# A change to a kernel

A Trainium2 kernel in raw Bass. Each change is traced through the code before it is run; then its result is given, and at the end why.

## The inputs

The reference program's inputs, by name, type and shape:

~~~text
x: float32 [4, 256, 48, 48]
L0_conv_w1: float32 [128, 256, 7, 7]
L0_conv_b1: float32 [128]
L0_conv_w2: float32 [49, 128, 1, 1]
L0_conv_b2: float32 [49]
L0_conv_bn_gamma: float32 [49]
L0_conv_bn_beta: float32 [49]
L0_conv_bn_mean: float32 [49]
L0_conv_bn_var: float32 [49]
L0_ffn_Wr: float32 [256, 8]
L0_ffn_br: float32 [8]
L0_ffn_W1: float32 [8, 256, 512]
L0_ffn_b1: float32 [8, 512]
L0_ffn_W2: float32 [8, 512, 256]
L0_ffn_b2: float32 [8, 256]
L0_ffn_gamma: float32 [256]
L0_ffn_beta: float32 [256]
~~~

## The kernel

This version passes the check below. Parts that the changes do not touch are left out, as marked.

~~~python
from contextlib import ExitStack
import concourse.bass as bass
from concourse import mybir
from concourse.bass import ds
ALU = mybir.AluOpType
ACT = mybir.ActivationFunctionType
F32 = mybir.dt.float32
F32R = mybir.dt.float32r
F16 = mybir.dt.float16
U32 = mybir.dt.uint32
I32 = mybir.dt.int32
AX = mybir.AxisListType
P = 128
B, C, HH, WW = 4, 256, 48, 48
KS = 7
TAPS = KS * KS
SIDE = HH // 2
# ... lines 18 to 21 left out
CC = C // P
CMID = 128
TR = 4
TT = TR * SIDE
NT = SIDE // TR
PAIRS = IMGS // 2
POINTS = [1.0, -1.0, 2.0, -2.0, -0.5, 0.0]
NP = len(POINTS) + 1
UNITS = 2 * NP - 1
QT = SIDE // 4
VT = QT + 1
CW = 32
HALF = 2 * SIDE * QT
ATT_SCALE = 1024.0
EPAD = 66
# ... lines 37 to 40 left out
W_SLOTS = 4
UV_STEPS, UP_STEPS = 7, 4
Y_STEPS = 14
# ... lines 44 to 46 left out
def point_norm(k):
    if k == NP - 1:
        return 1.0
    d = 1.0
    for j, b in enumerate(POINTS):
        if j != k:
            d *= POINTS[k] - b
    return 1.0 / d
class Steps:
    def __init__(self, eng, sem, run, per, first=0):
        self.eng, self.sem, self.base, self.n = eng, sem, run * per, first
    def did(self, ins):
        self.n += 1
        ins.then_inc(self.sem, 1)
# ... lines 61 to 70 left out
def is_first(q):
    return isinstance(q, int) and q == 0
# ... lines 73 to 81 left out
def conv_phase(nc, xt, w1p, b1, w2, b2, bn_gamma, bn_beta, bn_mean, bn_var, ident_d, xn_d, attn_d):
    PIECES = CC * KS
    PADS = 4 + 2 + 3 + W_SLOTS
    with ExitStack() as ctx:
# ... lines 86 to 91 left out
        U = sb("U", [P, 2, UNITS, PIECES, CMID], F16)
        VR = SIDE + KS - 1
        V = sb("V", [P, 2, 2, NP, CC, 2, VR * VT], F16)
# ... lines 95 to 99 left out
        work = sb("work", [P, WORK], F32)
# ... lines 101 to 119 left out
        mxp = sb("mxp", [P, PIECES], F32)
        sg = sb("sg", [P, 6], F32)
        pM = ps("pM", [P, 4, 512])
        pX = ps("pX", [P, 2, 512])
        pL = ps("pL", [P, 512])
# ... lines 125 to 128 left out
        w_seen = sem("w_seen")
        wmax_ready = sem("wmax_ready")
# ... lines 131 to 133 left out
        up_step = sem("up_step")
        t_free = sem("t_free")
# ... lines 136 to 143 left out
        xT_used = sem("xT_used")
        v_step = sem("v_step")
        vhi_ready = sem("vhi_ready")
        vlo_ready = sem("vlo_ready")
        m_ready = sem("m_ready")
        m_copied = sem("m_copied")
        y_step = sem("y_step")
# ... lines 151 to 156 left out
        alo_ready = sem("alo_ready")
        w_loaded = [sem(f"w_loaded{s}") for s in range(W_SLOTS)]
# ... lines 159 to 167 left out
        def is_last(q):
            return isinstance(q, int) and q == PAIRS - 1
        wst = [V[:, 1, s // 2].rearrange("p k c i n -> p (k c i n)").bitcast(F32)[
            :, (s % 2) * 8 * CMID:(s % 2 + 1) * 8 * CMID] for s in range(W_SLOTS)]
        TU = UNITS - 3
        Tu = work[:, 0:2 * TU * CMID].rearrange("p (s u n) -> p s u n", s=2, n=CMID)
        Au = sd[:, :, :].rearrange("p k n -> p (k n)")[:, 0:8 * CMID].rearrange("p (k g n) -> p k g n", k=4, g=2)
        def taps_of(sl):
            return wst[sl].rearrange("p (g j n) -> p j g n", g=2, j=4)
        def piece_loop(eng, body):
            with eng.Fori(0, PIECES // W_SLOTS) as j:
                body(j * W_SLOTS, j, W_SLOTS)
            body(PIECES // W_SLOTS * W_SLOTS, PIECES // W_SLOTS, PIECES % W_SLOTS)
        def w_turns(sl):
            return PIECES // W_SLOTS + (sl < PIECES % W_SLOTS)
# ... lines 183 to 188 stand in the diff
        @block.sync
        def _(sp):
            sp.dma_start(w2s[:, :], w2).then_inc(par_loaded, 16)
            for k, v in enumerate((b2, bn_gamma, bn_beta, bn_mean, bn_var)):
                sp.dma_start(bnp[:, k:k + 1], v).then_inc(par_loaded, 16)
            sp.dma_start(b1s[:, :], b1).then_inc(par_loaded, 16)
            sp.dma_start(ident[:, :], ident_d).then_inc(par_loaded, 16)
            for i in range(2):
                sp.sem_inc(at_stored[i], 16)
            sp.sem_inc(t_free, 2)
            def load_x(q, i):
                if not is_first(q):
                    sp.wait_ge(xn_stored[i], 16 * q)
                    sp.wait_ge(xT_ready, 8 * q - 4 + 4 * i)
                src = xt[ds((2 * q + i) * PIX, PIX), :].rearrange("(t p) c -> p t c", p=TT)
                sp.dma_start(xa[:, i, :, :], src).then_inc(x_loaded[i], 16)
            def store_xn(q, i):
                sp.wait_ge(ln_step, (q + 1) * LN_STEPS - (1 - i) * NT)
                dst = xn_d[ds((2 * q + i) * PIX, PIX), :].rearrange("(t p) c -> p t c", p=TT)
                sp.dma_start(dst, xa[:, i, :, :]).then_inc(xn_stored[i], 16)
            def store_attn(q, i):
                sp.wait_ge(alo_ready, 4 * q + 2 * i + 2)
                sp.dma_start(attn_d[:, :, ds((2 * q + i) * PIX, PIX)],
                             aTs[:, i, :, :]).then_inc(at_stored[i], 16)
            load_x(0, 0)
            load_x(0, 1)
            def load_w(k, sl):
                sp.dma_start(wst[sl][:, 0:KS * CMID],
                             w1p[ds(k, 1), :, :].rearrange("a p n -> (a p) n")).then_inc(w_loaded[sl], 16)
            def load_sweep(used, value):
                for k in range(W_SLOTS):
                    load_w(k, k)
                def group(j, pieces):
                    for sl in range(pieces):
                        sp.wait_ge(used, W_SLOTS * j + sl + value)
                        load_w(W_SLOTS * j + sl, sl)
                with sp.Fori(1, PIECES // W_SLOTS) as j:
# ... lines 226 to 239 stand in the diff
                    if not (isinstance(q, int) and q >= PAIRS - 2):
                        for i in range(2):
                            load_x(q + 2, i)
                if not is_first(q):
                    for i in range(2):
                        store_attn(q - 1, i)
            body(0)
            with sp.Fori(1, PAIRS - 2) as q:
# ... lines 248 to 256 left out
        def _(pool):
            def zero_pads(par, zeroed):
                for part in range(2):
                    v = V[:, par, part].rearrange("p k c i n -> p (k c i) n")
                    nc.gpsimd.memset(v[:, :, 0:3 * VT], 0.0).then_inc(zeroed, 1)
                    nc.gpsimd.memset(v[:, :, (VR - 3) * VT:VR * VT], 0.0).then_inc(zeroed, 1)
# ... lines 263 to 265 left out
            nc.gpsimd.memset(c[:, :, 3 + SIDE:CW], 0.0).then_inc(pads_zeroed, 1)
# ... lines 267 to 269 left out
            for sl in range(W_SLOTS):
                nc.gpsimd.memset(wst[sl][:, KS * CMID:(KS + 1) * CMID], 0.0).then_inc(pads_zeroed, 1)
# ... lines 272 to 279 left out
            pool.wait_ge(wmax_ready, 1)
            nc.gpsimd.partition_all_reduce(sg[:, 1:2], sg[:, 0:1], P,
                                           bass.bass_isa.ReduceOp.max).then_inc(wmax_all, 1)
            add, sub = ALU.add, ALU.subtract
            def points_one(first, j, pieces):
                for sl in range(pieces):
                    s = Steps(pool, up_step, first + sl, UP_STEPS)
                    g = taps_of(sl)
                    pool.wait_ge(w_loaded[sl], 16 * (j + w_turns(sl) + 1))
                    pool.wait_ge(t_free, first + sl + 1)
                    s.did(nc.gpsimd.tensor_tensor(Au[:, 0], g[:, 0], g[:, 2], add))
                    s.did(nc.gpsimd.tensor_tensor(Au[:, 1], g[:, 1], g[:, 3], add))
                    s.settle()
                    s.did(nc.gpsimd.tensor_tensor(Tu[:, sl % 2, 0:2], Au[:, 0], Au[:, 1], add))
                    s.did(nc.gpsimd.tensor_tensor(Tu[:, sl % 2, 2:4], Au[:, 0], Au[:, 1], sub))
                    s.settle()
            piece_loop(pool, points_one)
            pool.wait_ge(t_free, PIECES + 2)
            zero_pads(1, odd_zeroed)
            with pool.Fori(1, PAIRS) as q:
                rsqrt(q, 0)
                rsqrt(q, 1)
        @block.scalar
        def _(act):
            act.wait_ge(pads_zeroed, PADS)
            act.wait_ge(par_loaded, 16 * 8)
            act.wait_ge(w2_turned, 2)
            nc.scalar.copy(w2T[:, :], pL[:, 0:TAPS]).then_inc(w2_ready, 1)
            nc.scalar.copy(brow[:, :, :], pL[0:1, None, P:P + TAPS].broadcast_to([1, NT, TAPS])
                           ).then_inc(w2_ready, 1)
            def plain(q, i, c):
                for h in range(2):
                    act.wait_ge(xT_ready, 8 * q + 4 * i + 2 * c + h + 1)
                    if not is_first(q):
                        act.wait_ge(v_step, (4 * q - 4 + 2 * i + c) * V_STEPS + V_READ)
                    nc.scalar.copy(
                        ch[:, i, c, h * (SIDE // 2):(h + 1) * (SIDE // 2), 3:3 + SIDE],
                        pX[:, h, 0:3 * TT].rearrange("p (r w) -> p r w", w=SIDE)
                    ).then_inc(xT_used, 1)
            def v_high(q, par, i, c):
                act.wait_ge(v_step, (4 * q + 2 * i + c + 1) * V_STEPS)
                if not (isinstance(q, int) and q < 2):
                    act.wait_ge(m_ready, NP * (q - 1))
                nc.scalar.copy(V[:, par, 0, :, c, i, 3 * VT:(3 + SIDE) * VT], vtile(work)
                               ).then_inc(vhi_ready, 1)
            def copy_m(q, k):
                act.wait_ge(m_ready, NP * q + 2 * k + 1)
                if not is_first(q):
                    act.wait_ge(y_step, (q - 1) * Y_STEPS + 2 * k + 2)
                nc.scalar.activation(msb[:, k, :], pM[:, 2 * k, 0:HALF], ACT.Copy,
                                     scale=point_norm(2 * k)).then_inc(m_copied, 1)
            def relu(q):
                act.wait_ge(y_step, (q + 1) * Y_STEPS)
                after(act, logits_ready, 2 * q)
                for r in range(4):
                    ins = nc.scalar.activation(k1[:, :].rearrange("p (n r) -> p r n", r=4)[:, r, :],
                                               ydata[:, r * HALF:(r + 1) * HALF], ACT.Relu,
                                               bias=b1s[:, 0:1], scale=sg[:, 4:5])
                ins.then_inc(k1_ready, 1)
            def exp(q, i):
                act.wait_ge(sm_step, q * SM_STEPS + i * SM_STEPS // 2 + 3)
                nc.scalar.activation(E[:, i, 0:NT * TAPS], E[:, i, 0:NT * TAPS], ACT.Exp).then_inc(exp_ready, 1)
            def a_high(q):
                for i in range(2):
                    act.wait_ge(at_stored[i], 16 * (q + 1))
                    for h in range(2):
# ... lines 346 to 355 stand in the diff
                    k = first + sl
                    g, hi = taps_of(sl), U[:, 0, :, ds(k, 1), :].rearrange("p u a n -> p u (a n)")
                    act.wait_ge(up_step, (k + 1) * UP_STEPS)
                    act.wait_ge(uv_step, (k + 1) * UV_STEPS)
                    nc.scalar.activation(hi[:, 0:TU], Tu[:, sl % 2], ACT.Copy, scale=sg[:, 3:4])
                    nc.scalar.activation(hi[:, TU:TU + 2], g[:, 0], ACT.Copy, scale=sg[:, 3:4])
                    nc.scalar.activation(hi[:, TU + 2:], g[:, 3, 0:1], ACT.Copy,
                                         scale=sg[:, 3:4]).then_inc(uhi_ready, 1)
# ... lines 364 to 377 stand in the diff
                copy_m(q, 1)
# ... lines 379 to 387 stand in the diff
                exp(PAIRS - 1, i)
            a_high(PAIRS - 1)
        @block.vector
        def _(dve):
            tt, stt = nc.vector.tensor_tensor, nc.vector.scalar_tensor_tensor
            Et = E[:, :, 0:NT * TAPS].rearrange("p i (t k) -> p i t k", k=TAPS)
            def ln(q):
# ... lines 395 to 412 left out
            E1 = work[:, 0:SIDE * CW].rearrange("p (r w) -> p r w", w=CW)
            o += SIDE * CW
            S = work[:, o:o + SIDE * 28].rearrange("p (r w) -> p r w", w=28)
            o += SIDE * 28
            Ux = work[:, o:o + SIDE * 14].rearrange("p (w r t) -> p w r t", r=SIDE, w=2)
            o += SIDE * 14
            Sd = work[:, o:o + SIDE * 14].rearrange("p (r t w) -> p r t w", r=SIDE, w=2)
            T = vtile(work).rearrange("p k (r t) -> p k r t", t=VT)
            S4 = S.rearrange("p r (t w) -> p r t w", w=4)
            E4 = E1.rearrange("p r (t w) -> p r t w", w=4)
            def v_head(q, i, c):
                s = Steps(dve, v_step, 4 * q + 2 * i + c, V_STEPS)
                D = ch[:, i, c, :, :]
                D2 = D.rearrange("p r (t w) -> p r t w", w=2)
                s.settle()
                dve.wait_ge(xT_used, 8 * q + 4 * i + 2 * c + 2)
                s.did(stt(E1[:, :, 0:30], D[:, :, 0:30], 0.5, D[:, :, 1:31], ALU.mult, ALU.add))
                s.did(stt(Sd.rearrange("p r t w -> p r (t w)"), D2[:, :, 0:14, 1], -4.0,
                          D2[:, :, 1:15, 1], ALU.mult, ALU.add))
                s.at(V_READ)
                s.settle()
                s.did(stt(S, E1[:, :, 0:28], -4.0, E1[:, :, 2:30], ALU.mult, ALU.add))
                s.did(tt(Ux[:, 0], E4[:, :, 0:VT, 3], E4[:, :, 0:VT, 1], ALU.subtract))
                s.did(tt(Ux[:, 1], E4[:, :, 1:VT + 1, 0], E4[:, :, 0:VT, 2], ALU.subtract))
                s.at(V_HEAD)
            def v_data(q, i, c):
                s = Steps(dve, v_step, 4 * q + 2 * i + c, V_STEPS, V_HEAD)
                s.settle()
                s.did(tt(T[:, 0], S4[:, :, :, 2], S4[:, :, :, 1], ALU.add))
                s.did(tt(T[:, 1], S4[:, :, :, 2], S4[:, :, :, 1], ALU.subtract))
                s.did(stt(T[:, 2], Ux[:, 0], 2.0, Ux[:, 1], ALU.mult, ALU.add))
                s.did(stt(T[:, 3], Ux[:, 0], -2.0, Ux[:, 1], ALU.mult, ALU.add))
                s.did(tt(T[:, 4], Sd[:, :, :, 1], Sd[:, :, :, 0], ALU.subtract))
                s.did(tt(T[:, 5], S4[:, :, :, 2], S4[:, :, :, 0], ALU.subtract))
                s.did(tt(T[:, 6], S4[:, :, :, 3], S4[:, :, :, 1], ALU.subtract))
                s.at(V_STEPS)
            def v_low(q, par, i, c):
                r = 4 * q + 2 * i + c
                dve.wait_ge(vhi_ready, r + 1)
                rows = slice(3 * VT, (3 + SIDE) * VT)
                tt(V[:, par, 1, :, c, i, rows], vtile(work), V[:, par, 0, :, c, i, rows],
                   ALU.subtract).then_inc(vlo_ready, 1)
                dve.wait_ge(vlo_ready, r + 1)
            y = [ydata[:, r * HALF:(r + 1) * HALF] for r in range(4)]
            def y_points(q, k):
                s = Steps(dve, y_step, q, Y_STEPS, 2 * k)
                dve.wait_ge(m_copied, 2 * q + k + 1)
                dve.wait_ge(m_ready, NP * q + 2 * k + 2)
                m = pM[:, 2 * k + 1, 0:HALF]
                norm = point_norm(2 * k + 1)
                s.did(stt(sd[:, 2 * k, :], m, norm, msb[:, k, :], ALU.mult, ALU.add))
                s.did(stt(sd[:, 2 * k + 1, :], m, -norm, msb[:, k, :], ALU.mult, ALU.add))
            def y_mid(q):
                s = Steps(dve, y_step, q, Y_STEPS, 4)
                s.settle()
                after(dve, k1_ready, q)
                s.did(tt(y[0], sd[:, 0, :], sd[:, 2, :], ALU.add))
                s.did(stt(y[1], sd[:, 3, :], 2.0, sd[:, 1, :], ALU.mult, ALU.add))
                s.did(stt(y[2], sd[:, 2, :], 4.0, sd[:, 0, :], ALU.mult, ALU.add))
                s.did(stt(y[3], sd[:, 3, :], 8.0, sd[:, 1, :], ALU.mult, ALU.add))
# ... lines 473 to 486 stand in the diff
                L = pL[0:TT, 0:NT * TAPS].rearrange("p (t k) -> p t k", t=NT)
                dve.wait_ge(logits_ready, 2 * q + i + 1)
                s.did(nc.vector.tensor_reduce(mx[:, i, :], L, AX.X, ALU.max))
                s.settle()
                s.did(nc.vector.tensor_scalar(mx[:, i, :], mx[:, i, :], 0.0, None, ALU.max))
                s.settle()
                s.did(stt(Et[:, i], L, 0.0, mx[:, i, :, None].broadcast_to([TT, NT, TAPS]),
                          ALU.max, ALU.subtract))
            def normalise(q, i):
                s = Steps(dve, sm_step, q, SM_STEPS, i * SM_STEPS // 2 + 3)
                dve.wait_ge(exp_ready, 2 * q + i + 1)
                s.did(nc.vector.tensor_reduce(sm[:, i, :], Et[:, i], AX.X, ALU.add))
                s.settle()
                s.did(nc.vector.reciprocal(sm[:, i, :], sm[:, i, :]))
                s.settle()
                s.did(nc.vector.tensor_scalar(sm[:, i, :], sm[:, i, :], ATT_SCALE, None, ALU.mult))
                s.settle()
                s.did(tt(Et[:, i], Et[:, i], sm[:, i, :, None].broadcast_to([TT, NT, TAPS]), ALU.mult))
            def a_low(q):
                for i in range(2):
                    for h in range(2):
                        dve.wait_ge(ahi_ready, 4 * q + 2 * i + h + 1)
                        cols = slice(h * 3 * TT, (h + 1) * 3 * TT)
                        tt(aTs[:, i, 1, cols], a_bank(i, h)[0:TAPS, 0:3 * TT], aTs[:, i, 0, cols],
                           ALU.subtract).then_inc(alo_ready, 1)
            dve.wait_ge(par_loaded, 16 * 8)
            s = Steps(dve, bn_step, 0, BN_STEPS)
            s.did(nc.vector.tensor_scalar(bnp[:, 5:6], bnp[:, 4:5], 1e-5, None, ALU.add))
            s.did(tt(bnp[:, 0:1], bnp[:, 0:1], bnp[:, 3:4], ALU.subtract))
            dve.wait_ge(bn_rstd, 1)
            s.did(tt(bnp[:, 7:8], bnp[:, 6:7], bnp[:, 1:2], ALU.mult))
            s.settle()
# ... lines 519 to 541 stand in the diff
            s.settle()
            s.did(nc.vector.tensor_scalar(sg[:, 2:3].bitcast(U32), sg[:, 1:2].bitcast(U32), 0x7F800000, None,
                                          ALU.bitwise_and))
            s.settle()
            s.did(nc.vector.tensor_scalar(sg[:, 4:5], sg[:, 2:3], 2.0 ** -10, None, ALU.mult))
            s.settle()
            s.did(nc.vector.reciprocal(sg[:, 3:4], sg[:, 4:5]))
            s.settle()
            s.at(SIG_STEPS)
            def u_points(k, j, sl):
# ... lines 552 to 555 left out
                dve.wait_ge(w_loaded[sl], 16 * (j + w_turns(sl) + 1))
                dve.wait_ge(t_free, k + 1)
                s.did(stt(A2, g[:, 2], 4.0, g[:, 0], ALU.mult, ALU.add))
                s.did(stt(A3, g[:, 3], 4.0, g[:, 1], ALU.mult, ALU.add))
                s.did(stt(pt(4), g[:, 3], -0.5, g[:, 2], ALU.mult, ALU.add))
                s.settle()
                s.did(stt(pt(2), A3, 2.0, A2, ALU.mult, ALU.add))
                s.did(stt(pt(3), A3, -2.0, A2, ALU.mult, ALU.add))
                s.did(stt(pt(4), pt(4), -0.5, g[:, 1], ALU.mult, ALU.add))
                s.settle()
                s.did(stt(pt(4), pt(4), -0.5, g[:, 0], ALU.mult, ALU.add))
                s.at(UV_STEPS)
                s.settle()
            def u_low(k, sl):
                g = taps_of(sl)
                hi = U[:, 0, :, ds(k, 1), :].rearrange("p u a n -> p u (a n)")
                lo = U[:, 1, :, ds(k, 1), :].rearrange("p u a n -> p u (a n)")
                dve.wait_ge(uhi_ready, k + 1)
                stt(lo[:, TU:TU + 2], g[:, 0], sg[:, 3:4], hi[:, TU:TU + 2], ALU.mult, ALU.subtract)
                stt(lo[:, TU + 2:], g[:, 3, 0:1], sg[:, 3:4], hi[:, TU + 2:], ALU.mult, ALU.subtract)
                stt(lo[:, 0:TU], Tu[:, sl % 2], sg[:, 3:4], hi[:, 0:TU], ALU.mult,
                    ALU.subtract).then_inc(t_free, 1)
            def u_pieces(first, j, pieces):
                for sl in range(pieces):
                    u_points(first + sl, j, sl)
                    if sl > 0:
                        u_low(first + sl - 1, sl - 1)
                u_low(first + pieces - 1, pieces - 1)
# ... lines 584 to 589 stand in the diff
                    v_data(q + 1, 0, 0)
# ... lines 591 to 620 stand in the diff
            for i in range(2):
                shift_logits(q, i)
                normalise(q, i)
            a_low(q)
        @block.tensor
        def _(pe):
            pe.wait_ge(par_loaded, 16 * 8)
            pe.wait_ge(bn_step, BN_STEPS)
            nc.tensor.transpose(pL[:, 0:TAPS], w2s[:, :], ident[0:TAPS, 0:TAPS]).then_inc(w2_turned, 1)
            nc.tensor.transpose(pL[0:1, P:P + TAPS], bnp[:, 0:1], ident[0:TAPS, 0:TAPS]).then_inc(w2_turned, 1)
            def turn_x(q, i, c):
                pe.wait_ge(ln_step, (q + 1) * LN_STEPS - (1 - i) * NT)
                for h in range(2):
                    if not (is_first(q) and i == 0 and c == 0):
                        pe.wait_ge(xT_used, 8 * q + 4 * i + 2 * c + h - 1)
                    for t in range(3):
                        last = nc.tensor.transpose(pX[:, h, t * TT:(t + 1) * TT],
                                                   xa[:, i, 3 * h + t, c * P:(c + 1) * P], ident[0:TT, 0:TT])
                    last.then_inc(xT_ready, 1)
            def conv(q, par, k):
                if k == 0:
                    pe.wait_ge(vlo_ready, 4 * (q + 1))
                if k < 3:
                    after(pe, y_step, q * Y_STEPS - (2, 1, 0)[k])
                elif k == 4:
                    pe.wait_ge(m_copied, 2 * q + 1)
                elif k == 5:
                    pe.wait_ge(y_step, q * Y_STEPS + 2)
                elif k == 6:
                    pe.wait_ge(m_copied, 2 * q + 2)
                work_list = [(g, ky, c, a, b) for g in range(2) if 2 * k + g < UNITS
                             for ky in range(KS) for c in range(CC) for a, b in ((0, 0), (0, 1), (1, 0))]
                for n, (g, ky, c, a, b) in enumerate(work_list):
                    v = V[:, par, b, k, c].rearrange("p i (r t) -> p i r t", t=VT)
                    last = nc.tensor.matmul(pM[:, k % 4, 0:HALF], U[:, a, 2 * k + g, c * KS + ky, :],
                                            v[:, :, ky:ky + SIDE, g:g + QT],
                                            start=(n == 0), stop=(n == len(work_list) - 1))
                last.then_inc(m_ready, 1)
            def logits(q, i):
                if i == 0:
                    pe.wait_ge(k1_ready, q + 1)
                if i == 1:
                    pe.wait_ge(sm_step, q * SM_STEPS + 3)
                L = pL[0:TT, 0:NT * TAPS]
                nc.tensor.matmul(L, ones[:, :], brow[:, :, :].rearrange("p t k -> p (t k)"),
                                 start=True, stop=False)
                for t in range(NT):
                    last = nc.tensor.matmul(L[:, t * TAPS:(t + 1) * TAPS],
                                            k1[:, (i * NT + t) * TT:(i * NT + t + 1) * TT], w2T[:, :],
                                            start=False, stop=(t == NT - 1))
                last.then_inc(logits_ready, 1)
            def turn_a(q, turned):
                for i in range(2):
                    pe.wait_ge(sm_step, q * SM_STEPS + (SM_STEPS // 2 + 3, SM_STEPS)[i])
                    if i == 1:
                        pe.wait_ge(xT_used, 8 * turned)
                    for h in range(2):
                        for t in range(3):
                            last = nc.tensor.transpose(a_bank(i, h)[0:EPAD, t * TT:(t + 1) * TT],
                                                       E[:, i, (3 * h + t) * TAPS:(3 * h + t) * TAPS + EPAD],
                                                       ident[0:TT, 0:TT])
                        last.then_inc(aT_ready, 1)
            for i in range(2):
# ... lines 684 to 696 stand in the diff
                if not is_last(q):
                    turn_x(q + 1, 1, 0)
# ... lines 699 to 713 stand in the diff
            turn_a(PAIRS - 1, PAIRS)
BLK = 3
R = KS // 2
EDGE = [w for w in range(SIDE) if w < R or w >= SIDE - R]
G0 = TT + SIDE * (TR - 1 - R - 1) + (SIDE - 1 - R)
GW = G0 + SIDE * (R - 1) + R + TT + TT
HHS = [(d, h) for d in (-1, 0, 1) for h in range(TR) if (d, h) not in ((-1, TR - 1), (1, 0))]
BI = IMGS // B
GROUPS = 2
GI = IMGS // GROUPS
BT = GI * NT
SLOT = 4
SBANKS = OBANKS = 4
SPREAD_BANKS = SIDE // SLOT
T_SUMS = 3
T_STEPS = T_SUMS + 2 * NT + 2
def spread_table():
    import numpy as np
    g = np.zeros((TAPS, len(EDGE) + 1, GW), np.float16)
    for v, w in enumerate([SIDE // 2] + EDGE):
        for ki in range(KS):
            for kj in range(KS):
                if 0 <= w + kj - R < SIDE:
                    g[ki * KS + kj, v, SIDE * ki + kj + G0] = 1
    return g
def attend_phase(nc, xt, xn_d, attn_d, spread_d, t_d, tn_d, mean):
    with ExitStack() as ctx:
# ... lines 741 to 749 left out
        X = sb("X", [TT, 2, NT, 2, C], F16)
# ... lines 751 to 761 left out
        pS = ctx.enter_context(nc.psum_tensor("pS", [P, SBANKS, 512], F32))
# ... lines 763 to 787 left out
        def _(sp):
# ... lines 789 to 794 left out
            def load_x(n):
                if n >= 2:
                    sp.wait_ge(t_step, (n - 2) * T_STEPS + T_SUMS)
                src = xt[n * PIX:(n + 1) * PIX, :].rearrange("(t p) c -> p t c", p=TT)
                sp.dma_start(xr[:, n % 2], src).then_inc(xr_loaded[n % 2], 16)
# ... lines 800 to 817 left out
        def _(pool):
            nc.gpsimd.memset(A[:, 0, :, (TR - 1) * SIDE:TR * SIDE], 0.0).then_inc(a_zeroed, 1)
            nc.gpsimd.memset(A[:, 2, :, 0:SIDE], 0.0).then_inc(a_zeroed, 1)
# ... lines 821 to 856 left out
        def _(act):
            def x_high(n):
# ... lines 859 to 861 left out
                nc.scalar.copy(X[:, n % 2, :, 0, :], xn[:, n % 2]).then_inc(xhi_ready, 1)
            def normalise(n):
                act.wait_ge(rstd_step, 2 * (n + 1))
                if n >= 2:
                    act.wait_ge(tn_stored[n % 2], 16 * (n // 2))
                    act.wait_ge(acc_step, n - 1)
                for t in range(NT):
                    last = nc.scalar.activation(tn[:, n % 2, t, :], ts_[:, n % 2, t, :], ACT.Identity,
                                                bias=shift[:, n % 2, t:t + 1],
                                                scale=rstd[:, n % 2, t:t + 1])
                last.then_inc(tn_ready, 1)
# ... lines 873 to 941 left out
        def _(pe):
            pe.wait_ge(g_loaded, 16)
            def spread_taps(g):
                pe.wait_ge(at_loaded, 16 * (g + 1))
                a = aT[:, :, :].rearrange("p a (n i) -> p (a n) i", i=TT)
                for u, (d, h, k) in enumerate(ITEMS):
                    after(pe, a_by_dve if u % 2 else a_by_act, (NU * g + u - SBANKS) // 2 + 1)
                    for w in range(k * SLOT, (k + 1) * SLOT):
# ... lines 950 to 952 left out
                        last = nc.tensor.matmul(pS[0:TT, u % SBANKS, o:o + 2 * BT],
                                                G[:, v, at:at + TT], a[:, :, h * SIDE + w],
                                                start=True, stop=True)
                    last.then_inc(spread, 1)
                pe.wait_ge(a_by_act, (NU // 2) * (g + 1))
                pe.wait_ge(a_by_dve, (NU // 2) * (g + 1))
            def attend(n):
                pe.wait_ge(xlo_ready, n + 1)
                for u in range(3):
# ... lines 962 to 964 left out
                    for t in (2 * u, 2 * u + 1):
                        terms = [(d, a, x) for d in (-1, 0, 1) if 0 <= t + d < NT
                                 for a, x in ((0, 0), (0, 1), (1, 0))]
                        for k, (d, a, x) in enumerate(terms):
                            last = nc.tensor.matmul(
# ... lines 970 to 972 left out
                    last.then_inc(o_ready, 1)
            def sum_tokens(b):
                for c in range(CC):
                    at = SUM_COLS + c * B + b
                    for t in range(NT):
                        last = nc.tensor.matmul(pS[:, 0, at:at + 1], acc[:, b, t, c * P:(c + 1) * P],
# ... lines 979 to 993 left out
CT = 3
CN = CT * P
# ... lines 996 to 1000 left out
def ffn_phase(nc, mean, t_d, tn_d, wr, br, ew1, eb1, ew2, eb2, gamma, beta, ident_d, out):
    with ExitStack() as ctx:
# ... lines 1003 to 1046 left out
        pT = ctx.enter_context(nc.psum_tensor("pT", [P, CC, 512], F32))
        pH = ctx.enter_context(nc.psum_tensor("pH", [P, 4, 512], F32))
        pY = ctx.enter_context(nc.psum_tensor("pY", [P, 2, 512], F32))
# ... lines 1050 to 1077 left out
        def _(sp):
# ... lines 1079 to 1096 left out
            def load_experts(b):
# ... lines 1098 to 1100 left out
                for k in range(TOPK):
# ... lines 1102 to 1106 left out
                    sp.dma_start(b2r[:, k], eb2[ds(e, 1), :].broadcast_to([P, C])).then_inc(w1_loaded, 16)
# ... lines 1108 to 1158 left out
        def _(act):
# ... lines 1160 to 1170 left out
            def split_w2(b):
# ... lines 1172 to 1174 left out
                for k in range(TOPK):
                    nc.scalar.activation(w2h[:, k], w2r[:, k], ACT.Copy,
                                         scale=wbc[:, ds(TOPK * b + k, 1)]).then_inc(w2hi_ready, 1)
# ... lines 1178 to 1183 left out
            def gelus(b, m):
# ... lines 1185 to 1187 left out
                for j in range(JB):
# ... lines 1189 to 1191 left out
                    for dst in (gf[:, j % 2, :], gh[:, s, j, :]):
                        last = nc.scalar.activation(dst, pH[:, j % 4, 0:CN], ACT.Gelu,
                                                    bias=b1c[:, j // FB, j % FB:j % FB + 1])
                    last.then_inc(gelu_done, 1)
# ... lines 1196 to 1217 left out
        def _(dve):
            tt, stt = nc.vector.tensor_tensor, nc.vector.scalar_tensor_tensor
# ... lines 1220 to 1274 left out
            def take_x(b, m):
                n, sl = CHUNKS * b + m, m % 2
                dve.wait_ge(xh_ready, n + 1)
                tt(xl[:, sl], pT[:, :, 0:CN], xh[:, sl].bitcast(F32), ALU.subtract).then_inc(xl_ready, 1)
# ... lines 1279 to 1346 left out
        def _(pe):
# ... lines 1348 to 1362 left out
            def turn_x(b, m):
                n, s = CHUNKS * b + m, m % 2
                pe.wait_ge(tnk_loaded[s], 16 * (CHUNKS // 2 * b + m // 2 + 1))
                after(pe, xl_ready, n)
                for c in range(CC):
                    for t in range(CT):
                        last = nc.tensor.transpose(pT[:, c, t * P:(t + 1) * P],
                                                   tnk[:, s, t, c * P:(c + 1) * P], ident[:, :])
                    last.then_inc(x_turned, 1)
            def layer1(b, m):
# ... lines 1373 to 1376 left out
                for j in range(JB):
# ... lines 1378 to 1381 left out
                    for i, (c, w, x) in enumerate(terms):
                        last = nc.tensor.matmul(pH[:, j % 4, 0:CN], w[:, k, c, f * P:(f + 1) * P], x[:, s, c, :],
                                                start=(i == 0), stop=(i == len(terms) - 1))
                    last.then_inc(h_ready, 1)
            def layer2(b, m):
# ... lines 1387 to 1390 left out
                for t in range(CT):
# ... lines 1392 to 1394 left out
                    for i, (j, g, w) in enumerate(terms):
                        last = nc.tensor.matmul(pY[:, (CT * m + t) % 2, 0:C], g[:, s, j, t * P:(t + 1) * P],
                                                w[:, j // FB, j % FB, :],
                                                start=(i == 0), stop=(i == len(terms) - 1))
                    last.then_inc(y_ready, 1)
# ... lines 1400 to 1458 left out
~~~

## The check

Each version is built for the chip and then run in the instruction-level simulator with its race detector on. The run must end, and the outputs must be finite and agree with the reference within bounds. A version can fail by a data race, a semaphore race, a deadlock, NaN or inf, wrong values, a read of memory that it has not written, or a refusal by the build. The simulator fills memory that was never written with NaN and refuses most reads of bytes that still belong to an earlier tile.

## Change 1, to the kernel above

~~~diff
--- before.py
+++ after.py
@@ -183,6 +183,10 @@
         def vtile(w):
             o = SIDE * (CW + 28 + 14 + 14)
             return w[:, o:o + NP * SIDE * VT].rearrange("p (k n) -> p k n", k=NP)
+        def m_bank(q, k):
+            if is_first(q) and k >= 4:
+                return (pX[:, 0, :], pX[:, 1, :], pL)[k - 4]
+            return pM[:, k % 4, :]
         def a_bank(i, h):
             return ((pA, pL), (pX[:, 0, :], pX[:, 1, :]))[i][h]
         block = ctx.enter_context(nc.Block())
@@ -226,14 +230,13 @@
                     group(j, W_SLOTS)
                 group(PIECES // W_SLOTS, PIECES % W_SLOTS)
             load_sweep(w_seen, 1 - W_SLOTS)
+            for i in range(2):
+                store_xn(0, i)
+            for i in range(2):
+                load_x(1, i)
             sp.wait_ge(w_seen, PIECES)
             load_sweep(t_free, 3 - W_SLOTS)
             def body(q):
-                if is_first(q):
-                    for i in range(2):
-                        store_xn(0, i)
-                    for i in range(2):
-                        load_x(1, i)
                 if not is_last(q):
                     for i in range(2):
                         store_xn(q + 1, i)
@@ -346,10 +349,14 @@
                         act.wait_ge(aT_ready, 4 * q + 2 * i + h + 1)
                         nc.scalar.copy(aTs[:, i, 0, h * 3 * TT:(h + 1) * 3 * TT],
                                        a_bank(i, h)[0:TAPS, 0:3 * TT]).then_inc(ahi_ready, 1)
-            for i in range(2):
-                for c in range(CC):
-                    plain(0, i, c)
-                    v_high(0, 0, i, c)
+            def prepare(q, par):
+                chunks = [(i, c) for i in range(2) for c in range(CC)]
+                plain(q, *chunks[0])
+                for n, chunk in enumerate(chunks):
+                    if n + 1 < len(chunks):
+                        plain(q, *chunks[n + 1])
+                    v_high(q, par, *chunk)
+            prepare(0, 0)
             act.wait_ge(sig_step, SIG_STEPS)
             def u_high(first, j, pieces):
                 for sl in range(pieces):
@@ -364,14 +371,19 @@
             piece_loop(act, u_high)
             act.wait_ge(odd_zeroed, 4)
             def body(q, par):
+                if is_first(q):
+                    copy_m(0, 0)
+                    copy_m(0, 1)
+                    relu(0)
+                    prepare(1, 1)
+                    return
                 copy_m(q, 0)
                 if not is_last(q):
                     for c in range(CC):
                         plain(q + 1, 0, c)
                     for c in range(CC):
                         v_high(q + 1, 1 - par, 0, c)
-                if not is_first(q):
-                    exp(q - 1, 0)
+                exp(q - 1, 0)
                 if not is_last(q):
                     plain(q + 1, 1, 0)
                     v_high(q + 1, 1 - par, 1, 0)
@@ -379,9 +391,8 @@
                 if not is_last(q):
                     plain(q + 1, 1, 1)
                     v_high(q + 1, 1 - par, 1, 1)
-                if not is_first(q):
-                    exp(q - 1, 1)
-                    a_high(q - 1)
+                exp(q - 1, 1)
+                a_high(q - 1)
                 relu(q)
             pair_loop(act, body)
             for i in range(2):
@@ -473,14 +484,14 @@
                 s.settle()
                 dve.wait_ge(m_ready, NP * q + 5)
                 for r in range(4):
-                    s.did(stt(y[r], pM[:, 0, 0:HALF], (-0.5) ** r * point_norm(4), y[r], ALU.mult, ALU.add))
+                    s.did(stt(y[r], m_bank(q, 4)[:, 0:HALF], (-0.5) ** r * point_norm(4), y[r], ALU.mult, ALU.add))
             def y_end(q):
                 s = Steps(dve, y_step, q, Y_STEPS, 12)
                 s.settle()
                 dve.wait_ge(m_ready, NP * q + 6)
-                s.did(stt(y[0], pM[:, 1, 0:HALF], point_norm(5), y[0], ALU.mult, ALU.add))
+                s.did(stt(y[0], m_bank(q, 5)[:, 0:HALF], point_norm(5), y[0], ALU.mult, ALU.add))
                 dve.wait_ge(m_ready, NP * q + 7)
-                s.did(tt(y[3], pM[:, 2, 0:HALF], y[3], ALU.add))
+                s.did(tt(y[3], m_bank(q, 6)[:, 0:HALF], y[3], ALU.add))
                 s.at(Y_STEPS)
             def shift_logits(q, i):
                 s = Steps(dve, sm_step, q, SM_STEPS, i * SM_STEPS // 2)
@@ -519,23 +530,27 @@
             s.did(nc.vector.tensor_scalar(w2s[:, :], w2s[:, :], bnp[:, 7:8], None, ALU.mult))
             s.did(stt(bnp[:, 0:1], bnp[:, 0:1], bnp[:, 7:8], bnp[:, 2:3], ALU.mult, ALU.add))
             s.at(BN_STEPS)
+            def prepare(q, par, between=lambda n: None):
+                chunks = [(i, c) for i in range(2) for c in range(CC)]
+                for n, chunk in enumerate(chunks):
+                    v_head(q, *chunk)
+                    if n > 0:
+                        v_low(q, par, *chunks[n - 1])
+                    v_data(q, *chunk)
+                    between(n)
+                v_low(q, par, *chunks[-1])
+            def magnitudes(turn):
+                for k in range(turn * W_SLOTS, min((turn + 1) * W_SLOTS, PIECES)):
+                    dve.wait_ge(w_loaded[k % W_SLOTS], 16 * (turn + 1))
+                    nc.vector.tensor_reduce(mxp[:, k:k + 1], wst[k % W_SLOTS][:, 0:KS * CMID], AX.X, ALU.max,
+                                            apply_absolute_value=True).then_inc(w_seen, 1)
+                if turn == PIECES // W_SLOTS:
+                    dve.wait_ge(w_seen, PIECES)
+                    nc.vector.tensor_reduce(sg[:, 0:1], mxp[:, :], AX.X, ALU.max).then_inc(wmax_ready, 1)
             ln(0)
+            magnitudes(0)
             dve.wait_ge(pads_zeroed, PADS)
-            for i in range(2):
-                for c in range(CC):
-                    v_head(0, i, c)
-                    if i + c > 0:
-                        v_low(0, 0, (2 * i + c - 1) // 2, (2 * i + c - 1) % 2)
-                    v_data(0, i, c)
-            v_low(0, 0, 1, 1)
-            def magnitudes(first, j, pieces):
-                for sl in range(pieces):
-                    dve.wait_ge(w_loaded[sl], 16 * (j + 1))
-                    nc.vector.tensor_reduce(mxp[:, ds(first + sl, 1)], wst[sl][:, 0:KS * CMID], AX.X, ALU.max,
-                                            apply_absolute_value=True).then_inc(w_seen, 1)
-            piece_loop(dve, magnitudes)
-            dve.wait_ge(w_seen, PIECES)
-            nc.vector.tensor_reduce(sg[:, 0:1], mxp[:, :], AX.X, ALU.max).then_inc(wmax_ready, 1)
+            prepare(0, 0, lambda n: magnitudes(n + 1) if n < PIECES // W_SLOTS else None)
             dve.wait_ge(wmax_all, 1)
             s = Steps(dve, sig_step, 0, SIG_STEPS)
             s.did(nc.vector.tensor_scalar(sg[:, 1:2], sg[:, 1:2], 2.0 ** -100, 2.0 ** 100, ALU.max, ALU.min))
@@ -584,6 +599,14 @@
             piece_loop(dve, u_pieces)
             dve.wait_ge(odd_zeroed, 4)
             def body(q, par):
+                if is_first(q):
+                    ln(1)
+                    y_points(0, 0)
+                    y_points(0, 1)
+                    y_mid(0)
+                    y_end(0)
+                    prepare(1, 1)
+                    return
                 if not is_last(q):
                     ln(q + 1)
                     v_head(q + 1, 0, 0)
@@ -591,30 +614,25 @@
                     v_head(q + 1, 0, 1)
                     v_low(q + 1, 1 - par, 0, 0)
                     v_data(q + 1, 0, 1)
-                if not is_first(q):
-                    shift_logits(q - 1, 0)
+                shift_logits(q - 1, 0)
                 if not is_last(q):
                     v_low(q + 1, 1 - par, 0, 1)
                 y_points(q, 0)
                 if not is_last(q):
                     v_head(q + 1, 1, 0)
                     v_data(q + 1, 1, 0)
-                if not is_first(q):
-                    normalise(q - 1, 0)
+                normalise(q - 1, 0)
                 if not is_last(q):
                     v_low(q + 1, 1 - par, 1, 0)
                     v_head(q + 1, 1, 1)
                     v_data(q + 1, 1, 1)
-                if not is_first(q):
-                    shift_logits(q - 1, 1)
+                shift_logits(q - 1, 1)
                 if not is_last(q):
                     v_low(q + 1, 1 - par, 1, 1)
-                if not is_first(q):
-                    normalise(q - 1, 1)
+                normalise(q - 1, 1)
                 y_points(q, 1)
                 y_mid(q)
-                if not is_first(q):
-                    a_low(q - 1)
+                a_low(q - 1)
                 y_end(q)
             pair_loop(dve, body)
             q = PAIRS - 1
@@ -684,13 +702,35 @@
                 for c in range(CC):
                     turn_x(0, i, c)
             pe.wait_ge(w2_ready, 2)
-            pe.wait_ge(t_free, PIECES + 2)
+            def conv_pieces():
+                pe.wait_ge(vlo_ready, 4)
+                pe.wait_ge(xT_used, 8)
+                for piece in range(PIECES):
+                    c, ky = divmod(piece, KS)
+                    pe.wait_ge(t_free, piece + 3)
+                    for k in range(NP):
+                        work_list = [(g, a, b) for g in range(2) if 2 * k + g < UNITS
+                                     for a, b in ((0, 0), (0, 1), (1, 0))]
+                        for n, (g, a, b) in enumerate(work_list):
+                            v = V[:, 0, b, k, c].rearrange("p i (r t) -> p i r t", t=VT)
+                            last = nc.tensor.matmul(m_bank(0, k)[:, 0:HALF], U[:, a, 2 * k + g, piece, :],
+                                                    v[:, :, ky:ky + SIDE, g:g + QT],
+                                                    start=(piece == 0 and n == 0),
+                                                    stop=(piece == PIECES - 1 and n == len(work_list) - 1))
+                        if piece == PIECES - 1:
+                            last.then_inc(m_ready, 1)
             def body(q, par):
+                if is_first(q):
+                    conv_pieces()
+                    pe.wait_ge(y_step, Y_STEPS)
+                    for i in range(2):
+                        for c in range(CC):
+                            turn_x(1, i, c)
+                    return
                 conv(q, par, 0)
                 if not is_last(q):
                     turn_x(q + 1, 0, 0)
-                if not is_first(q):
-                    logits(q - 1, 0)
+                logits(q - 1, 0)
                 if not is_last(q):
                     turn_x(q + 1, 0, 1)
                 conv(q, par, 1)
@@ -699,15 +739,12 @@
                 conv(q, par, 2)
                 if not is_last(q):
                     turn_x(q + 1, 1, 1)
-                if not is_first(q):
-                    logits(q - 1, 1)
+                logits(q - 1, 1)
                 for k in range(3, NP - 1):
                     conv(q, par, k)
-                if not is_first(q):
-                    turn_a(q - 1, q + 1 if is_last(q) else q + 2)
+                turn_a(q - 1, q + 1 if is_last(q) else q + 2)
                 conv(q, par, NP - 1)
-                if not is_first(q):
-                    pe.wait_ge(alo_ready, 4 * q)
+                pe.wait_ge(alo_ready, 4 * q)
             pair_loop(pe, body)
             logits(PAIRS - 1, 0)
             logits(PAIRS - 1, 1)
~~~

### Trace

1. The hunks, in diff order.
   - `m_bank(q, k)`: for pair 0, points 4, 5, 6 go to `pX[:, 0]`, `pX[:, 1]`, `pL`; otherwise `pM[:, k % 4]`.
   - Sync queue: `store_xn(0, i)` and `load_x(1, i)` move between the two weight sweeps.
   - Scalar queue: `prepare` issues one `plain` ahead of each `v_high`; body(0) becomes `copy_m` twice, `relu(0)`, `prepare(1, 1)`; the `is_first` guards go.
   - Vector queue: `y_mid`/`y_end` read `m_bank`; `magnitudes(turn)` is static and interleaved with `prepare(0, 0)`; body(0) is ln(1), y of pair 0, `prepare(1, 1)`.
   - Tensor queue: `pe.wait_ge(t_free, PIECES + 2)` is removed; `conv_pieces` accumulates seven banks piece by piece; body(0) then turns all of x(1).

2. Accumulation in `conv_pieces`. PIECES = 2·7 = 14, NP = 7, UNITS = 13, HALF = 2·24·6 = 288 fp32, which fits a bank of 512. Question: do seven open groups clear one another? The Trainium skill's PSUM page says a first matmul clears the bits of its own 2 KiB bank on the quadrants written. The banks are pM 0–3, pX 0–1 and pL, all distinct. `start=(piece == 0 and n == 0)` fires once per k and covers all 288 columns. Piece 7, k = 2 adds; piece 13 ends with `stop`. For k = 6 only g = 0 satisfies 12 + g < 13, so its list has three entries and still starts and stops. Sums are the same terms as in `conv`, with piece = c·7 + ky and `divmod(piece, KS)` giving c, ky back. Each group keeps its own partial sum.

3. U and V under those matmuls. `pe.wait_ge(t_free, piece + 3)`: sync adds 2, and each `u_low` adds 1 on its last `stt`. Piece 0 needs 3, meaning one `u_low`; piece 6 needs 9, meaning seven; piece 13 needs 16 = PIECES + 2. Could sync's 2 arrive late and mix the count? `u_points` waits `t_free, k + 1`, so k = 0 already needs sync's increment before any `u_low`. The increment sits on the third `stt` of a FIFO engine, and `u_low` waited `uhi_ready, k + 1`, so high and low halves of piece k are both written. ACT and DVE meanwhile write other piece indices, disjoint bytes. V parity 0 is complete at `vlo_ready` 4; the weight slots `wst` lie in `V[:, 1]`, so the second sweep never touches what PE reads.

4. Borrowed banks before the first write. pX was read by `plain(0)`: four chunks by two halves gives `xT_used` 8, and PE waits for 8. pL held the turned w2 and bias row; `pe.wait_ge(w2_ready, 2)` stands just before. Both old readers are done.

5. Borrowed banks afterwards. m_ready is incremented once per k in piece 13, in order 1..7. `copy_m(0, 0)` needs 1, `copy_m(0, 1)` needs 3 (pM bank 2), `y_points` need 2 and 4, `y_mid` 5 (pX 0), `y_end` 6 and 7 (pX 1, pL). PE, after its last matmul on a bank, goes only to other banks, so no bank is shared between engines. Then `pe.wait_ge(y_step, Y_STEPS)` precedes `turn_x(1)` into pX and, later, `logits(0, 0)` into pL. `conv(1, par, k)` for k < 3 needs y_step 12, 13, 14, already reached; bank 3 was read at y step 3–4. No early overwrite remains. Vector operands are one PSUM input plus one SBUF input, and the bank slices index exactly as `a_bank`'s do.

6. `magnitudes` static. PIECES // 4 = 3. Turn 0 runs after ln(0); `prepare` calls n = 0, 1, 2 → turns 1, 2, 3; n = 3 gives none. Turn 3 covers k = 12, 13, then waits w_seen 14 and produces `wmax_ready`. Waits 16·(turn + 1) match each slot's load count. Turn 0 precedes `pads_zeroed`, but it reads columns 0:7·128, which the DMA writes; the memset covers only columns from 7·128 on. No unwritten read.

7. Deadlock among the setup queues. The first sweep waits only on w_seen; its last group needs up to 4·3 + 1 + 1 − 4 = 10, reached in turn 2. DVE gets to turn 2 after v_data(1), which needs `plain(1)` and v_high(0). ACT order is plain 0, plain 1, v_high 0, plain 2, v_high 1, plain 3, v_high 2, v_high 3. v_head(1) wants xT_used 4, from plain 1, issued before v_high 0; v_low(0) wants vhi_ready 1, after v_data(0). PE turns wait only on xT_used and ln_step. Nothing there waits on sync beyond loads already issued.

8. Early `load_x(1, i)`. It waits `xn_stored[i]` 16 and `xT_ready` 4 + 4i. The last value, 8, needs `turn_x(0, 1, 1)`, which needs xT_used 6 at h = 1, from plain 2. None of these needs the second sweep, so sync continues. The wait on xT_ready also covers PE's reads of xa, and `store_xn` covers ln's. No overwrite.

9. Body(0) across queues. DVE ln(1) has its x; Pool reaches `rsqrt(1, …)` after `odd_zeroed`, which DVE waited for too. ACT `relu(0)` waits y_step 14, then `plain(1, 0, 0)`, which PE feeds after the same wait. `prepare(1, 1)` writes V parity 1 after `odd_zeroed`, which Pool raises after t_free 16, so all weight reads are over. T in `work` is reused only after v_low's own `vlo_ready` wait. Sync's body(0) waits ln_step for x(1), then xT_ready 12 and 16, which turn_x(1) provides. The order closes without a cycle.

10. Guards removed for q ≥ 1. `pair_loop` is left out, but the removed `is_first(q)` tests on a plain integer show q = 0 handled as an integer, and each new branch returns. From body(1): vlo_ready 8, k1_ready 1 from relu(0), m_ready 7 before `v_high(2, 0)` overwrites parity 0; conv_pieces raises exactly 7, the last on its final matmul. Counts stay aligned.

11. Weighing. No fault was met. The riskiest new access is the use of pX and pL as accumulators; `xT_used` 8 and `w2_ready` 2 close its front, and `pe.wait_ge(y_step, Y_STEPS)` closes its back. The remaining doubt lies in left-out lines such as ln and `pair_loop`. The forecast is a pass.

Verdict before the run: it passes the check (chance of passing: 88 in 100).

### Result

The version failed with a data race.

~~~text
RaceCondition: Single-core race (core 0)
WRITE(work) without proper synchronization with prior op READ(work) which is DVE instruction #101, but this WRITE is only synchronized with DVE instructions through #98.
Prior Instruction I-1157 : DVE TensorScalarPtr wait:S[v_step]>=38 out=[dt.float32@work_set+768:[[3288, 128], [1, 672]]] in=[dt.float32@work_set:[[3288, 128], [32, 24], [1, 28]], -4, dt.float32@work_set+2:[[3288, 128], [32, 24], [1, 28]]] op0=AluOpType.mult reverse0=False op1=AluOpType.add reverse1=False apply_transpose=False is_tensor_scalar_addr=False is_scalar_tensor_tensor=True is_tensor_tensor_scan=False negate_second_output=False  update:S[v_step]++1
Current Instruction I-341 :  PL TensorTensor wait:S[up_step]>=R[Pool_tmp_338] out=[dt.float32@work_set:[[3288, 128], [1, 256]]] in=[dt.float32@sd_set:[[1152, 128], [1, 256]], dt.float32@sd_set+256:[[1152, 128], [1, 256]]] op=AluOpType.add  update:S[up_step]++1
~~~

## Trying a fix

The Pool write covers `work` floats 0 to 255, which is `Tu[:, 0, 0:2]`, the add in `points_one`. The unfinished DVE read is the `S` operation of a `v_head`: it reads `E1`, and its wait `v_step` >= 38 fits the fourth chunk of pair 0, since a chunk has 5 + 7 = 12 steps and 38 = 3·12 + 2. `prepare(0, 0, lambda ...)` runs turn 3 of `magnitudes` after `v_data` of the third chunk, so `wmax_ready` now precedes the last `v_head`; #98 is that final reduction, then `E1`, `Sd`, `S` as #99 to #101. Formerly it followed every `v_low`. `Tu` spans 0 to 2559 and also overlaps `T`, which starts at 2112. Pool therefore has to wait for all four `v_low`. Waiting on `vlo_ready` 4 also covers ACT's reads of `T`, and leaves the early maximum and its all-reduce in place.

~~~diff
--- before.py
+++ after.py
@@ -297,4 +297,5 @@
                     s.did(nc.gpsimd.tensor_tensor(Tu[:, sl % 2, 2:4], Au[:, 0], Au[:, 1], sub))
                     s.settle()
+            pool.wait_ge(vlo_ready, 4)
             piece_loop(pool, points_one)
             pool.wait_ge(t_free, PIECES + 2)
~~~

The fourth `vlo_ready` increment follows every DVE use of `work` in `prepare(0, 0)`, and each `v_low` waited for its `v_high`, so both old readers are ordered before the first `Tu` write. The fourth increment needs only the setup chain, which does not depend on `points_one`, so no cycle appears. Later increments come from DVE after the four counted ones, so the count is sound. The risk is another fault in left-out lines that the first hid. Chance of passing: 87 in 100.

The patched version passed the check.

The run confirms that `pool.wait_ge(vlo_ready, 4)` closes the reported race and hides no second fault that the check finds; the patched version was not run on a chip. The patch cures the fault and keeps every hunk of the change. The first two adds into `Au`, which lie in `sd`, now also wait for pair 0. The overlap with `T` was not a reason for the wait: `points_one` writes only units 0 to 3 of each half of `Tu`, which are columns 0 to 511 and 1280 to 1791, and `T` starts at 2112. What Pool has to wait for is the end of the fourth chunk's use of `E1`, `S`, `Ux` and `Sd`, that is its `v_head` and `v_data`; the fourth `v_low` comes after both, so the wait covers them and orders slightly more than is needed. The hunks passed together, and no run tested one alone.

## Why change 1 failed

Two accesses to the same bytes from different engines, of which at least one is a write, need an order through semaphores. The message finds such an order missing for this WRITE and READ of `work`, and the Trainium skill's overview says that the engines run in parallel and synchronise only through semaphores. Before the change, the place of `magnitudes` after `v_low(0, 0, 1, 1)` in DVE's own order protected `work`. A chip has the same missing order, so parts of E1, S, Ux or Sd may be overwritten early; whether timing exposes it is not run.

The trace in hindsight. Step 6 read "turns 1, 2, 3; n = 3 gives none" and "produces `wmax_ready`", checked that the magnitudes were counted and loaded, and stopped. It never asked what that semaphore had also been proving to Pool.

No step visited Pool's `points_one`. Step 3 treated the setup writes as U and V only, and step 9 considered `work` only against DVE's own reuse.

The printed line `Tu = work[:, 0:2 * TU * CMID]`, beside `E1 = work[:, 0:SIDE * CW]`, shows the overlap: 2560 columns against 768. `if n < PIECES // W_SLOTS` shows that the last turn precedes the fourth chunk. Step 11's forecast of a pass is false, and it ranked the PSUM accumulators as the riskiest access, wrongly. It also placed the remaining doubt in left-out lines, although the lines that decide this fault are printed. The one line added in the patched version uses only names that are printed.

To carry over. When a producer is moved earlier among its neighbours, list every engine that waits on its semaphore, directly or through a DMA, and check which finished work the old position also proved, above all for a scratch buffer that is aliased under two names.
